# A change to a kernel

A Trainium2 kernel in Tile for eight cores. Each change is traced through the code before it is run; then its result is given, and at the end why.

## The inputs

From the reference program:

~~~python
kernel_name = 'mk_prb_d1_jaxref_r4_f01439'
_drawn_inputs = setup_float32
def setup_float32(seed: int=0):
    np.random.seed(seed)
    _w = jnp.asarray
    def _L0_attn_setup():
        import jax, jax.numpy as jnp
        import numpy as np
        D_MODEL = 256
        NUM_HEADS = 16
        D_K = D_MODEL // NUM_HEADS
        ROPE_THETA = 10000.0
        def _apply_rope(t):
            S, dk = (t.shape[-2], t.shape[-1])
            inv_freq = 1.0 / ROPE_THETA ** (jnp.arange(0, dk, 2) / dk)
            angles = jnp.outer(jnp.arange(S), inv_freq)
            cos = jnp.repeat(jnp.cos(angles), 2, axis=-1).astype(t.dtype)
            sin = jnp.repeat(jnp.sin(angles), 2, axis=-1).astype(t.dtype)
            t_even = t[..., 0::2]
            t_odd = t[..., 1::2]
            t_rot = jnp.stack([-t_odd, t_even], axis=-1).reshape(t.shape)
            return t * cos + t_rot * sin
        key = jax.random.key(0)
        kx, kq, kk, kv, ko = jax.random.split(key, 5)
        B, S = (4, 512)
        std = (2.0 / (D_MODEL + D_MODEL)) ** 0.5
        def w(k):
            return jax.random.truncated_normal(k, -3.0, 3.0, (D_MODEL, D_MODEL), jnp.float32) * std
        return {'x': jax.random.normal(kx, (B, S, D_MODEL), jnp.float32), 'Wq': w(kq), 'Wk': w(kk), 'Wv': w(kv), 'Wo': w(ko)}
    _L0_attn_in = _L0_attn_setup()
    def _L0_ffn_setup():
        import jax, jax.numpy as jnp
        import numpy as np
        B, S, H, E = (2, 512, 256, 16)
        key = jax.random.key(0)
        k0, k1, k2, k3 = jax.random.split(key, 4)
        tokens = jax.random.normal(k0, (B, S, H), dtype=jnp.float32)
        gate_w = jax.random.normal(k1, (E, H), dtype=jnp.float32) * H ** (-0.5)
        expert_w = jax.random.normal(k2, (E, H, H), dtype=jnp.float32) * H ** (-0.5)
        expert_b = jax.random.normal(k3, (E, H), dtype=jnp.float32) * 0.01
        return {'tokens': tokens, 'gate_w': gate_w, 'expert_w': expert_w, 'expert_b': expert_b}
    _L0_ffn_in = _L0_ffn_setup()
    _d = {'L0_attn_x': _L0_attn_in['x'], 'L0_attn_Wq': _L0_attn_in['Wq'], 'L0_attn_Wk': _L0_attn_in['Wk'], 'L0_attn_Wv': _L0_attn_in['Wv'], 'L0_attn_Wo': _L0_attn_in['Wo'], 'L0_ffn_gate_w': _L0_ffn_in['gate_w'], 'L0_ffn_expert_w': _L0_ffn_in['expert_w'], 'L0_ffn_expert_b': _L0_ffn_in['expert_b']}
    _x0 = _d['L0_attn_x']
    _d['L0_attn_x'] = jax.random.normal(jax.random.fold_in(jax.random.key(0), 1), (8, 1024, 256), dtype=_x0.dtype)
    del _x0
    return _d
def setup_float32(seed=0):
    import zlib
    import numpy as np
    out = dict(_drawn_inputs(seed))
    spreads = {}
    factors = {'L0_ffn_expert_b': 26.919}
    for name, (base, spread) in spreads.items():
        noise = np.random.default_rng([zlib.crc32(name.encode()), seed]).standard_normal(out[name].shape)
        drawn = base * np.exp(spread * noise) if base else spread * noise
        out[name] = jnp.asarray(drawn.astype(out[name].dtype))
    for name, factor in factors.items():
        out[name] = (out[name] * factor).astype(out[name].dtype)
    return out
def setup_inputs():
    return {k: jnp.asarray(v).astype(jnp.bfloat16) for k, v in setup_float32(0).items()}
~~~

## The kernel

This version passes the check below.

~~~python
import numpy as np
import concourse.bass as bass
from concourse import mybir
from contextlib import ExitStack
ACT = mybir.ActivationFunctionType
ALU = mybir.AluOpType
AX = mybir.AxisListType
BF = mybir.dt.bfloat16
F16 = mybir.dt.float16
F32 = mybir.dt.float32
U16 = mybir.dt.uint16
U32 = mybir.dt.uint32
I32 = mybir.dt.int32
CORES = ("core_a", "core_b", "hbm")
CAP = 192
NSLOT = 16 * CAP
PLAN = True
SAFE = 272.0
def input_shard_spec():
    return {"L0_attn_x": (CORES, None, None)}
def _consts():
    import ml_dtypes
    bf = ml_dtypes.bfloat16
    d = np.arange(16)
    inv = 1.0 / 10000.0 ** ((2 * (d // 2)) / 16.0)
    ang = np.arange(1024)[None, :] * inv[:, None]
    cos = np.cos(ang)
    sin = np.sin(ang) * np.where(d % 2 == 0, -1.0, 1.0)[:, None]
    tab = np.stack([np.tile(cos, (8, 1)), np.tile(sin, (8, 1)),
                    np.tile(cos * 0.25, (8, 1)), np.tile(sin * 0.25, (8, 1))], axis=1)
    tab = tab.reshape(128, 4, 4, 256).transpose(0, 2, 1, 3).astype(bf)
    p = np.arange(128)[:, None]
    m = np.arange(128)[None, :]
    head = p // 16 == np.arange(8)[None, :]
    cb = np.concatenate([
        np.eye(128),
        head.astype(float),
        head * 16.0,
        (p <= m).astype(float),
        (p < m).astype(float),
        np.broadcast_to(m % 16, (128, 128)),
        np.broadcast_to(np.arange(CAP)[None, :], (128, CAP)),
        np.where(m > p, -1e30, 0.0),
    ], axis=1).astype(bf)
    cf = np.concatenate([
        (p % 16 == m % 16).astype(float),
        head * 2.0,
        2.0 * (128 * np.arange(8)[None, :] + p),
        np.broadcast_to(np.arange(16)[None, :], (128, 16)),
        (p // 16 % 2 == np.arange(2)[None, :]).astype(float),
    ], axis=1).astype(np.float32)
    return tab, cb, cf
def kernel(tc, ins, outs):
    nc = tc.nc
    x_d = ins["L0_attn_x"][0].rearrange("(t p) d -> p t d", p=128)
    out = outs[0]
    tab_np, cb_np, cf_np = _consts()
    tab_d = nc.inline_tensor(tab_np, name="rope_tab")
    cb_d = nc.inline_tensor(cb_np, name="const_bf")
    cf_d = nc.inline_tensor(cf_np, name="const_f32")
    E = mybir.EngineType
    with ExitStack() as es:
        cst = es.enter_context(tc.sbuf_pool(name="cst", bufs=1))
        wk = es.enter_context(tc.sbuf_pool(name="wk", bufs=3))
        ptp = es.enter_context(tc.sbuf_pool(name="ptp", bufs=5))
        ps_s = es.enter_context(tc.psum_pool(name="ps_s", bufs=2))
        ps_v = es.enter_context(tc.psum_pool(name="ps_v", bufs=2))
        ps_m = es.enter_context(tc.psum_pool(name="ps_m", bufs=2))
        es.enter_context(tc.manual_schedule())
        V_, A_, P_, T_ = nc.vector, nc.scalar, nc.gpsimd, nc.tensor
        def misc(shape, dt):
            return ps_m.tile(shape, dt, name="m", tag="m")
        A_.preload_act_table_set("natural_log_exp_and_others")
        x = cst.tile([128, 8, 256], BF, name="x")
        xr = cst.tile([128, 8, 256], BF, name="xr")
        W = {}
        for nm in ("k", "q", "v", "o"):
            W[nm] = cst.tile([128, 2, 256], BF, name="w" + nm)
        cb = cst.tile([128, 848], BF, name="cb")
        tab = cst.tile([128, 4, 4, 256], BF, name="tab")
        cf = cst.tile([128, 162], F32, name="cf")
        gwT = cst.tile([128, 2, 16], BF, name="gwT")
        xT = cst.tile([128, 2, 1024], BF, name="xT")
        eb = cst.tile([1, 4096], BF, name="eb")
        ewT = cst.tile([128, 2, 4096], BF, name="ewT")
        y_d = nc.dram_tensor("y_rows", (NSLOT, 256), BF)
        def wsrc(nm):
            return ins["L0_attn_W" + nm].rearrange("(c p) o -> p c o", p=128)
        ld = nc.sync.dma_start
        ld(out=x[:, 0:2, :], in_=x_d[:, 0:2, :])
        ld(out=W["k"][:], in_=wsrc("k"))
        ld(out=W["q"][:], in_=wsrc("q"))
        ld(out=cb[:, 0:272], in_=cb_d[:, 0:272])
        ld(out=tab[:, 0], in_=tab_d[:, 0])
        ld(out=cf[:], in_=cf_d[:, :])
        ld(out=x[:, 2:8, :], in_=x_d[:, 2:8, :])
        ld(out=W["v"][:], in_=wsrc("v"))
        ld(out=tab[:, 1:4], in_=tab_d[:, 1:4])
        ld(out=cb[:, 272:848], in_=cb_d[:, 272:848])
        ld(out=W["o"][:], in_=wsrc("o"))
        ld(out=xr[:], in_=x_d)
        ld(out=eb[:], in_=ins["L0_ffn_expert_b"].rearrange("e d -> (e d)").unsqueeze(0))
        nc.sync.dma_start_transpose(out=xT[:], in_=ins["L0_attn_x"][0])
        nc.sync.dma_start_transpose(out=gwT[:], in_=ins["L0_ffn_gate_w"][:, :])
        for i in range(8):
            nc.sync.dma_start_transpose(out=ewT[:, :, 512 * i:512 * i + 512], in_=ins["L0_ffn_expert_w"].rearrange("e d h -> (e d) h")[512 * i:512 * i + 512, :])
        eye, blk, blk16, dmask, tri = cb[:, 0:128], cb[:, 128:136], cb[:, 136:144], cb[:, 144:272], cb[:, 272:400]
        mod16, colno, cmask = cb[:, 400:528], cb[:, 528:720], cb[:, 720:848]
        A16, blk2, tok2, iota16, par = cf[:, 0:128], cf[:, 128:136], cf[:, 136:144], cf[:, 144:160], cf[:, 160:162]
        eps = cst.tile([128, 1], F32, name="eps")
        V_.memset(eps[:], 1e-5)
        mhalf = cst.tile([128, 8], F32, name="mhalf")
        V_.memset(mhalf[:], -0.5)
        ones = cst.tile([128, 512], BF, name="ones")
        V_.memset(ones[:], 1.0)
        ind = cst.tile([128, 6], BF, name="ind")
        V_.memset(ind[:], 0.0)
        g = cst.tile([128, 4], F32, name="g")
        Q = cst.tile([128, 2, 1024], BF, name="Q")
        K = cst.tile([128, 2, 2, 1024], BF, name="K")
        V = cst.tile([128, 8, 16, 17], BF, name="V")
        pw = ps_v.tile([128, 512], F32, name="pv", tag="pv")
        def warm(n):
            for i in range(n):
                T_.matmul(pw[:], lhsT=ones[:, 0:128], rhs=ones[:], start=True, stop=True, skip_group_check=True)
        warm(10)
        for nm in ("k", "q"):
            Wr = cst.tile([128, 2, 256], BF, name="wr" + nm)
            src = W[nm][:].rearrange("p c (i two) -> p (c i) two", two=2)
            dst = Wr[:].rearrange("p c (i two) -> p (c i) two", two=2)
            P_.tensor_copy(out=dst[:, :, 0:1], in_=src[:, :, 1:2])
            P_.tensor_copy(out=dst[:, :, 1:2], in_=src[:, :, 0:1])
            W["r" + nm] = Wr
        st = cst.tile([128, 8, 6], F32, name="st")
        mv = cst.tile([128, 8, 2], F32, name="mv")
        rstd = cst.tile([128, 8], F32, name="rstd")
        lv = cst.tile([128, 8], F32, name="lv")
        xn = cst.tile([128, 8, 256], BF, name="xn")
        xnT = cst.tile([128, 1024, 2], BF, name="xnT")
        o_sb = cst.tile([128, 8, 256], BF, name="o_sb")
        y_sb = cst.tile([128, 8, 256], BF, name="y_sb")
        xm = cst.tile([128, 8, 256], F32, name="xm")
        def stats(ts):
            for t in ts:
                V_.bn_stats(out=st[:, t, :], in_=x[:, t, :])
                V_.bn_aggr(out=mv[:, t, :], in_=st[:, t, :])
            sl = slice(ts[0], ts[-1] + 1)
            if ts[0] == 0:
                A_.activation(lv[:, sl], mv[:, sl, 1], ACT.Ln, bias=eps[:])
                A_.activation(rstd[:, sl], lv[:, sl], ACT.Exp, scale=-0.5)
                return
            P_.tensor_scalar(out=lv[:, sl], in0=mv[:, sl, 1], scalar1=1e-5, scalar2=None, op0=ALU.add)
            P_.tensor_tensor(out=rstd[:, sl], in0=lv[:, sl], in1=mhalf[:, sl], op=ALU.pow)
        def norm(ts):
            for t in ts:
                V_.tensor_scalar(out=xn[:, t, :], in0=x[:, t, :], scalar1=mv[:, t, 0:1], scalar2=rstd[:, t:t + 1], op0=ALU.subtract, op1=ALU.mult)
        def flip(qr):
            p = misc([128, 2, 256], BF)
            for v in range(2):
                for c in range(2):
                    T_.transpose(p[:, c, 128 * v:128 * v + 128], xn[:, 2 * qr + v, 128 * c:128 * c + 128], eye)
            V_.tensor_copy(out=xnT[:, 256 * qr:256 * qr + 256, :].rearrange("p n c -> p c n"), in_=p[:])
        sqs, qraw = {}, {}
        def rope(qr, ki, c):
            nm = "kq"[ki]
            cs = slice(256 * qr, 256 * qr + 256)
            p = misc([128, 2, 256], F32)
            for b, w in enumerate((W[nm], W["r" + nm])):
                for ic in range(2):
                    T_.matmul(p[:, b, :], lhsT=w[:, ic, 128 * c:128 * c + 128], rhs=xnT[:, cs, ic], start=ic == 0, stop=ic == 1, skip_group_check=True)
            t12 = wk.tile([128, 2, 256], BF, name="t12")
            V_.tensor_tensor(out=t12[:], in0=p[:], in1=tab[:, qr, 2 * ki:2 * ki + 2, :], op=ALU.mult)
            if ki == 0:
                r = wk.tile([128, 256], BF, name="r")
                rv = r[:]
            else:
                if qr not in qraw:
                    qraw[qr] = wk.tile([128, 2, 256], BF, name="qraw")
                rv = qraw[qr][:, c, :]
            V_.tensor_tensor(out=rv, in0=t12[:, 0, :], in1=t12[:, 1, :], op=ALU.add)
            if qr not in sqs:
                sqs[qr] = wk.tile([128, 2, 2, 256], BF, name="sq")
            if ki == 0:
                for s_ in range(2):
                    if qr == 0:
                        A_.mul(K[:, s_, c, cs], rv, par[:, s_:s_ + 1])
                    else:
                        V_.tensor_scalar(out=K[:, s_, c, cs], in0=rv, scalar1=par[:, s_:s_ + 1], scalar2=None, op0=ALU.mult)
            if qr == 0 and ki == 1:
                A_.activation(sqs[qr][:, ki, c, :], rv, ACT.Square)
            else:
                P_.tensor_tensor(out=sqs[qr][:, ki, c, :], in0=rv, in1=rv, op=ALU.mult)
        def values(qr):
            p = misc([128, 2, 256], F32)
            for v in range(2):
                t = 2 * qr + v
                for ic in range(2):
                    T_.matmul(p[:, v, :], lhsT=xnT[:, 128 * t:128 * t + 128, ic], rhs=W["v"][:, ic, :], start=ic == 0, stop=ic == 1, skip_group_check=True)
            src = p[:].rearrange("p v (h d) -> p v h d", d=16)
            if qr <= 1:
                A_.copy(V[:, 2 * qr:2 * qr + 2, :, 0:16], src)
            else:
                V_.tensor_copy(out=V[:, 2 * qr:2 * qr + 2, :, 0:16], in_=src)
        def guard1(qr):
            p = misc([128, 2, 2, 16], F32)
            sq = sqs[qr]
            first = True
            for ki in range(2):
                for c in range(2):
                    for v in range(2):
                        T_.matmul(p[:, ki, v, 8 * c:8 * c + 8], lhsT=sq[:, ki, c, 128 * v:128 * v + 128], rhs=(blk, blk16)[ki],
                                  start=first, stop=(ki, c, v) == (1, 1, 1), skip_group_check=True)
                        first = False
            mx = wk.tile([128, 1], F32, name="mx")
            V_.tensor_reduce(out=mx[:], in_=p[:].rearrange("p a b c -> p (a b c)"), axis=AX.X, op=ALU.max)
            V_.tensor_scalar(out=ind[:, qr + 1:qr + 2], in0=mx[:], scalar1=SAFE, scalar2=indf[:, qr:qr + 1], op0=ALU.is_gt, op1=ALU.max)
            V_.tensor_copy(out=indf[:, qr + 1:qr + 2], in_=ind[:, qr + 1:qr + 2])
        def guard2(qr):
            p = misc([128, 1], F32)
            T_.matmul(p[:], lhsT=ones[:, 0:128], rhs=ind[:, qr + 1:qr + 2], start=True, stop=True)
            V_.tensor_scalar(out=g[:, qr:qr + 1], in0=p[:], scalar1=0.5, scalar2=None, op0=ALU.is_lt)
            V_.tensor_scalar(out=Q[:, :, 256 * qr:256 * qr + 256], in0=qraw[qr][:], scalar1=g[:, qr:qr + 1], scalar2=None, op0=ALU.mult)
        indf = cst.tile([128, 5], F32, name="indf")
        V_.memset(indf[:], 0.0)
        def hsj(h):
            return h % 2, h // 8, 32 * ((h % 8) // 2)
        class Unit:
            def __init__(self, qt0, heads, last=False):
                self.qt0, self.heads = qt0, heads
                self.pv = None
                self.kbs = [qt0, qt0 + 1] + list(range(qt0))
                self.n = {}
                self.pt = {}
                self.s = {}
            def scores(self, kb, fill=0):
                qs = max(self.qt0, kb)
                n = (self.qt0 + 2 - qs) * 128
                s = ps_s.tile([128, 2, 2, 256], F32, name="s", tag="s")
                while fill > 0:
                    w = min(fill, 512)
                    T_.matmul(s[:, 0].rearrange("p a n -> p (a n)")[:, 0:w], lhsT=ones[:, 0:128], rhs=ones[:, 0:w], start=True, stop=True, skip_group_check=True)
                    fill -= w
                for i in (0, 2, 1, 3):
                    s_, c, r = hsj(self.heads[i])
                    T_.matmul(s[:, i // 2, i % 2, 0:n], lhsT=K[r:r + 32, s_, c, 128 * kb:128 * kb + 128],
                              rhs=Q[r:r + 32, c, 128 * qs:128 * qs + n], start=True, stop=True, skip_group_check=True)
                self.s[kb] = s
            def exps(self, kb):
                qs = max(self.qt0, kb)
                n = (self.qt0 + 2 - qs) * 128
                s = self.s.pop(kb)
                pt = ptp.tile([128, 2, 2, 256], BF, name="pt", tag="pt")
                A_.activation(pt[:, :, :, 0:n], s[:, :, :, 0:n], ACT.Exp)
                self.pt[kb] = pt
            def mask(self, kb):
                if kb < self.qt0:
                    return None
                pt = self.pt[kb]
                if self.qt0 < 4:
                    P_.affine_select(out=pt[:, :, :, 0:128], in_=pt[:, :, :, 0:128], pattern=[[0, 2], [0, 2], [1, 128]],
                                     base=0, channel_multiplier=-1, compare_op=ALU.is_ge, fill=0.0)
                    return "pool"
                pm = pt[:].rearrange("p a b n -> p (a b) n")[:, :, 0:128]
                V_.tensor_tensor(out=pm, in0=pm, in1=dmask.unsqueeze(1).to_broadcast([128, 4, 128]), op=ALU.mult)
                return "dve"
            def pvs(self, kb):
                qs = max(self.qt0, kb)
                if self.pv is None:
                    self.pv = ps_v.tile([128, 2, 4, 17], F32, name="pv", tag="pv")
                pt = self.pt.pop(kb)
                for qt in range(qs, self.qt0 + 2):
                    for i, h in enumerate(self.heads):
                        T_.matmul(self.pv[:, qt - self.qt0, i, :], lhsT=pt[:, i // 2, i % 2, 128 * (qt - qs):128 * (qt - qs) + 128],
                                  rhs=V[:, kb, h, :], start=kb == self.kbs[0] and qt == qs and i == 0,
                                  stop=kb == self.kbs[-1] and qt == self.qt0 + 1 and i == 3, skip_group_check=True)
                if kb == self.kbs[-1]:
                    rec = wk.tile([128, 2, 4], F32, name="rec")
                    V_.reciprocal(rec[:], self.pv[:, :, :, 16])
                    ov = o_sb[:, self.qt0:self.qt0 + 2, 16 * self.heads[0]:16 * self.heads[0] + 64].rearrange("p t (h d) -> p t h d", d=16)
                    V_.tensor_tensor(out=ov, in0=self.pv[:, :, :, 0:16], in1=rec[:].unsqueeze(3).to_broadcast([128, 2, 4, 16]), op=ALU.mult)
        oTs = {}
        def fin1(t):
            p = misc([128, 2, 128], BF)
            for c in range(2):
                T_.transpose(p[:, c, :], o_sb[:, t, 128 * c:128 * c + 128], eye)
            oTs[t] = wk.tile([128, 2, 128], BF, name="oT", tag="oT%d" % (t % 2))
            V_.tensor_copy(out=oTs[t][:], in_=p[:])
        def fin2(t, k0=0, k1=5, pool=None):
            if k0 == 0:
                pos[t] = misc([128, 256], F32)
            po = pos[t]
            for k in range(k0, k1):
                if k == 0:
                    l, r = eye, xr[:, t, :]
                elif k < 3:
                    l, r = dg[t][:, k - 1, :], yg[:, k - 1, t, :]
                else:
                    l, r = oTs[t][:, k - 3, :], W["o"][:, k - 3, :]
                T_.matmul(po[:], lhsT=l, rhs=r, start=k == 0, stop=k == 4)
            if k1 == 5:
                V_.tensor_copy(out=y_sb[:, t, :], in_=po[:])
        pos, dg = {}, {}
        yg = cst.tile([128, 2, 8, 256], BF, name="yg")
        def diag(t):
            dg[t] = wk.tile([128, 2, 128], BF, name="dg")
            for k in range(2):
                V_.tensor_scalar(out=dg[t][:, k, :], in0=eye, scalar1=R["w2"][:, k, t:t + 1], scalar2=None, op0=ALU.mult)
        R = {}
        def tl(name, shape, dt):
            R[name] = cst.tile(shape, dt, name=name)
            return R[name]
        tl("S_sb", [128, 16], F32)
        def route1():
            pS = misc([128, 16], F32)
            for c in range(2):
                T_.matmul(pS[:], lhsT=ones[:, 0:128], rhs=gwT[:, c, :], start=c == 0, stop=c == 1)
            V_.tensor_copy(out=R["S_sb"][:], in_=pS[:])
        def route2():
            pl = misc([128, 8, 16], F32)
            for t in range(8):
                for c in range(2):
                    T_.matmul(pl[:, t, :], lhsT=xT[:, c, 128 * t:128 * t + 128], rhs=gwT[:, c, :], start=c == 0 and t == 0, stop=c == 1 and t == 7, skip_group_check=True)
            nrm, lg = tl("nrm", [128, 8, 16], F32), tl("lg", [128, 8, 16], F32)
            V_.tensor_tensor(out=nrm[:], in0=mv[:, :, 0:1].to_broadcast([128, 8, 16]), in1=R["S_sb"][:].unsqueeze(1).to_broadcast([128, 8, 16]), op=ALU.mult)
            V_.tensor_tensor(out=lg[:], in0=pl[:], in1=nrm[:], op=ALU.subtract)
            V_.tensor_tensor(out=lg[:], in0=lg[:], in1=rstd[:].unsqueeze(2).to_broadcast([128, 8, 16]), op=ALU.mult)
        def route3():
            lg = R["lg"]
            m8, i8 = tl("m8", [128, 8, 8], F32), tl("i8", [128, 8, 8], U32)
            for t in range(8):
                V_.max(out=m8[:, t, :], in_=lg[:, t, :])
                V_.max_index(out=i8[:, t, :], in_max=m8[:, t, :], in_values=lg[:, t, :])
        def route4():
            ef, OH, M = tl("ef", [128, 2, 8], F32), tl("OH", [128, 2, 8, 16], BF), tl("M", [128, 8, 16], BF)
            V_.tensor_copy(out=ef[:], in_=R["i8"][:, :, 0:2].rearrange("p t k -> p k t"))
            for k in range(2):
                V_.tensor_tensor(out=OH[:, k], in0=iota16.unsqueeze(1).to_broadcast([128, 8, 16]), in1=ef[:, k, :].unsqueeze(2).to_broadcast([128, 8, 16]), op=ALU.is_equal)
            V_.tensor_tensor(out=M[:], in0=OH[:, 0], in1=OH[:, 1], op=ALU.add)
        def route5(lo, hi):
            if lo == 0:
                R["pp"] = misc([128, 8, 16], F32)
            pp, M = R["pp"], R["M"]
            for t in range(lo, hi):
                for u in range(t + 1):
                    T_.matmul(pp[:, t, :], lhsT=tri if u == t else ones[:, 0:128], rhs=M[:, u, :], start=t == 0, stop=t == 7 and u == 7, skip_group_check=True)
        def route6():
            OH, ef, pp = R["OH"], R["ef"], R["pp"]
            rk = tl("rk", [128, 2, 8, 16], F32)
            for k in range(2):
                V_.tensor_tensor(out=rk[:, k], in0=pp[:], in1=OH[:, k], op=ALU.mult)
            rank, okm = tl("rank", [128, 2, 8], F32), tl("okm", [128, 2, 8], F32)
            V_.tensor_reduce(out=rank[:], in_=rk[:], axis=AX.X, op=ALU.add)
            V_.tensor_scalar(out=okm[:], in0=rank[:], scalar1=float(CAP), scalar2=None, op0=ALU.is_lt)
            slot, sd = tl("slot", [128, 2, 8], F32), tl("sd", [128, 2, 8], F32)
            V_.scalar_tensor_tensor(out=slot[:], in0=ef[:], scalar=float(CAP), in1=rank[:], op0=ALU.mult, op1=ALU.add)
            V_.scalar_tensor_tensor(out=sd[:], in0=slot[:], scalar=-4000.0, in1=okm[:], op0=ALU.add, op1=ALU.mult)
            si, li, lf = tl("si", [128, 2, 8], I32), tl("li", [128, 2, 2, 8], I32), tl("lf", [128, 2, 16], F32)
            V_.tensor_scalar(out=si[:], in0=sd[:], scalar1=4000.0, scalar2=None, op0=ALU.add)
            V_.tensor_scalar(out=li[:, 0], in0=si[:], scalar1=15, scalar2=None, op0=ALU.bitwise_and)
            V_.tensor_scalar(out=li[:, 1], in0=si[:], scalar1=4, scalar2=None, op0=ALU.logical_shift_right)
            V_.tensor_copy(out=lf[:], in_=li[:].rearrange("p a k t -> p a (k t)"))
        def route7(lo, hi):
            if lo == 0:
                R["pid"] = misc([128, CAP], F32)
            for kt in range(lo, hi):
                L = wk.tile([128, 128], BF, name="L")
                V_.tensor_scalar(out=L[:], in0=mod16, scalar1=R["lf"][:, 0, kt:kt + 1], scalar2=None, op0=ALU.is_equal)
                Rr = wk.tile([128, CAP], F16, name="Rr")
                V_.tensor_scalar(out=Rr[:], in0=colno, scalar1=R["lf"][:, 1, kt:kt + 1], scalar2=tok2[:, kt % 8:kt % 8 + 1], op0=ALU.is_equal, op1=ALU.mult)
                T_.matmul(R["pid"][:], lhsT=L[:], rhs=Rr[:], start=kt == 0, stop=kt == 15)
            if hi == 16:
                V_.tensor_copy(out=tl("ix", [128, CAP], U16)[:], in_=R["pid"][:])
        def route8():
            sc = tl("sc", [128, 2, 8], U32)
            V_.tensor_tensor(out=sc[:], in0=R["slot"][:], in1=R["okm"][:], op=ALU.mult)
        def route10():
            lg, m8 = R["lg"], R["m8"]
            ex, Z = tl("ex", [128, 8, 16], F32), tl("Z", [128, 2, 8], F32)
            V_.tensor_tensor(out=ex[:], in0=lg[:], in1=m8[:, :, 0:1].to_broadcast([128, 8, 16]), op=ALU.subtract)
            V_.tensor_tensor(out=Z[:, 1], in0=m8[:, :, 1], in1=m8[:, :, 0], op=ALU.subtract)
        def route11():
            ex, Z = R["ex"], R["Z"]
            A_.activation(ex[:], ex[:], ACT.Exp)
            A_.activation(Z[:, 1], Z[:, 1], ACT.Exp)
        def route12():
            ex, Z = R["ex"], R["Z"]
            w2, wf = tl("w2", [128, 2, 8], F32), tl("wf", [128, 2, 8], F32)
            V_.tensor_reduce(out=Z[:, 0], in_=ex[:], axis=AX.X, op=ALU.add)
            V_.reciprocal(wf[:, 0], Z[:, 0])
            V_.tensor_tensor(out=wf[:, 1], in0=wf[:, 0], in1=Z[:, 1], op=ALU.mult)
            V_.tensor_tensor(out=w2[:], in0=wf[:], in1=R["okm"][:], op=ALU.mult)
        xg = cst.tile([128, NSLOT, 2], BF, name="xg")
        def gather(i):
            P_.indirect_copy(xg[:, 512 * i:512 * i + 512, :], xnT[:], R["ix"][:, 32 * i:32 * i + 32], i_know_this_is_slow=True)
        def expert(m):
            p = misc([128, 256], F32)
            cuts = {0: ((0, 128, 0),), 1: ((0, 64, 0), (64, 128, 1)), 2: ((0, 128, 1),)}[m % 3]
            for lo, hi, de in cuts:
                e = 2 * (m // 3) + de
                for c in range(2):
                    T_.matmul(p[lo:hi, :], lhsT=xg[:, 128 * m + lo:128 * m + hi, c], rhs=ewT[:, c, 256 * e:256 * e + 256], start=c == 0, stop=False, skip_group_check=True)
                T_.matmul(p[lo:hi, :], lhsT=ones[0:1, 0:hi - lo], rhs=eb[0:1, 256 * e:256 * e + 256], start=False, stop=True, skip_group_check=True)
            if m % 3 == 0:
                R["yb"] = wk.tile([128, 3, 256], BF, name="yb")
            V_.tensor_scalar(out=R["yb"][:, m % 3, :], in0=p[:], scalar1=0.0, scalar2=None, op0=ALU.max)
            if m % 3 == 2:
                nc.sync.dma_start(out=y_d[128 * (m - 2):128 * (m + 1), :].rearrange("(i p) d -> p i d", p=128), in_=R["yb"][:])
        def pick(t, k):
            P_.indirect_dma_start(out=yg[:, k, t, :], out_offset=None, in_=y_d[:, :], in_offset=bass.IndirectOffsetOnAxis(ap=R["sc"][:, k, t:t + 1], axis=0))
        stats([0, 1])
        norm([0, 1])
        flip(0)
        warm(3)
        for c in range(2):
            rope(0, 0, c)
            warm(2)
            rope(0, 1, c)
            warm(2)
        values(0)
        warm(3)
        stats([2, 3])
        P_.memset(V[:, :, :, 16:17], 1.0)
        guard1(0)
        warm(3)
        norm([2, 3])
        guard2(0)
        warm(1)
        flip(1)
        warm(2)
        steps = []
        for ch in range(4):
            for h0 in (0, 4, 8, 12):
                u = Unit(2 * ch, [h0, h0 + 1, h0 + 2, h0 + 3])
                steps += [(u, kb) for kb in u.kbs]
        n = len(steps)
        cur = {"pe": 0.0, "dve": 0.0, "pool": 0.0, "act": 0.0}
        jobs = []
        def job(name, f, *a, dep=(), ph=(), cols=0, by=None, bank=False):
            jobs.append(dict(name=name, f=f, a=a, dep=dep, ph=ph, cols=cols, by=by, bank=bank))
        def q_jobs(qr, by):
            for ki, c in ((0, 0), (1, 0), (0, 1), (1, 1)):
                job("rope%d%d%d" % (qr, ki, c), rope, qr, ki, c, dep=("flip%d" % qr,), ph=(("pe", .53), ("dve", .85 if ki else 1.25), ("pool", .63)), cols=1024, by=by, bank=True)
            job("v%d" % qr, values, qr, dep=("flip%d" % qr,), ph=(("pe", .53), ("dve", .6) if qr > 1 else ("act", .48)), cols=1024, by=by, bank=True)
            job("ga%d" % qr, guard1, qr, dep=tuple("rope%d%d%d" % (qr, ki, c) for ki in range(2) for c in range(2)), ph=(("pe", .1), ("dve", .4)), by=by, bank=True)
            job("gb%d" % qr, guard2, qr, dep=("ga%d" % qr,), ph=(("pe", .02), ("dve", .4)), by=by, bank=True)
        def n_jobs(qr):
            ts = [2 * qr, 2 * qr + 1]
            job("st%d" % qr, stats, ts, ph=(("dve", .85), ("pool", 1.)))
            job("no%d" % qr, norm, ts, dep=("st%d" % qr,), ph=(("dve", .55),))
            job("flip%d" % qr, flip, qr, dep=("no%d" % qr,), ph=(("pe", .27), ("dve", .6)), cols=512, bank=True)
        q_jobs(1, 7)
        n_jobs(2)
        q_jobs(2, 23)
        n_jobs(3)
        job("r1", route1, ph=(("pe", .02), ("dve", .1)), bank=True)
        job("r2", route2, dep=("r1", "st3"), ph=(("pe", .45), ("dve", .7)), cols=256, bank=True)
        job("r3", route3, dep=("r2",), ph=(("dve", 1.4),))
        job("r4", route4, dep=("r3",), ph=(("dve", .8),))
        job("r10", route10, dep=("r3",), ph=(("dve", .3),))
        job("r5", route5, 0, 8, dep=("r4",), ph=(("pe", .95),), cols=576, bank="pp")
        job("r6", route6, dep=("r5",), ph=(("dve", 1.6),), bank="-pp")
        job("r11", route11, dep=("r10",), ph=(("act", .3),))
        for i in range(4):
            job("r7%d" % i, route7, 4 * i, 4 * i + 4, dep=("r6",) if i == 0 else ("r7%d" % (i - 1),), ph=(("dve", 1.6), ("pe", .4)) + ((("dve", .3),) if i == 3 else ()), cols=768, bank="pid" if i == 0 else ("-pid" if i == 3 else False))
        job("r8", route8, dep=("r6",), ph=(("dve", .1),))
        job("r12", route12, dep=("r11", "r6"), ph=(("dve", .4),))
        for i in range(6):
            job("ga_%d" % i, gather, i, dep=("r73", "flip3"), ph=(("pool", 2.95),))
        q_jobs(3, 47)
        for m in range(24):
            job("ex%d" % m, expert, m, dep=("ga_%d" % ((128 * m + 127) // 512),) + (("ex%d" % (m - 1),) if m else ()), ph=(("pe", .4 if m % 3 != 1 else .8), ("dve", .34)), cols=512 if m % 3 != 1 else 1024, bank=True)
        for t in range(8):
            for k in range(2):
                job("pk%d%d" % (t, k), pick, t, k, dep=("ex23", "st_y"), ph=(("pool", .96),))
        for t in range(6):
            job("di%d" % t, diag, t, dep=("r12", "pk%d0" % t), ph=(("dve", .3),))
            job("f1%d" % t, fin1, t, dep=("di%d" % t,), ph=(("pe", .13), ("dve", .34)), cols=256, bank=True)
            job("f2%d" % t, fin2, t, dep=("f1%d" % t, "pk%d1" % t, "ch%d" % (t // 2)), ph=(("pe", .66), ("dve", .34)), cols=1280, bank=True)
        for t in (6, 7):
            job("di%d" % t, diag, t, dep=("r12", "pk%d0" % t), ph=(("dve", .3),))
        SEM, S_T, PV_T = .15, .27, .22
        fin_t = {"flip1": 0.0, "st_y": 0.0}
        hold, banks = {}, [0.0, 0.0]
        exp_end, s_rdy, p_rdy, log = {-1: 0.0}, {}, {}, []
        def try_job(j, limit):
            if not all(d in fin_t for d in j["dep"]):
                return False
            t = max([fin_t[d] for d in j["dep"]] + [0.0])
            b = None
            if j["bank"] and str(j["bank"])[0] != "-":
                b = min((x for x in (0, 1) if x not in hold.values()), key=lambda x: banks[x], default=None)
                if b is None:
                    return False
                t = max(t, banks[b])
            c2, tt = dict(cur), t
            for k, (e, d) in enumerate(j["ph"]):
                start = max(c2[e], tt)
                if start - c2[e] > .3 and k == 0 and start > limit - .5 * d:
                    return False
                c2[e] = start + d
                tt = c2[e] + SEM
                if e == "pe" and c2[e] > limit + .1:
                    return False
                if e == "act" and start > limit - .2:
                    return False
                if e == "dve" and start > limit + .3:
                    return False
                if e == "pool" and start > limit + 1.0:
                    return False
            cur.update(c2)
            if isinstance(j["bank"], str):
                if j["bank"][0] == "-":
                    banks[hold.pop(j["bank"][1:])] = tt
                else:
                    hold[j["bank"]] = b
            elif b is not None:
                banks[b] = tt
            fin_t[j["name"]] = tt
            if j["name"] == "ex23":
                fin_t["st_y"] = tt + 2.5
            return True
        def run_jobs(limit, until=None):
            out = []
            while True:
                for j in jobs:
                    if try_job(j, limit):
                        jobs.remove(j)
                        out.append(j)
                        j["f"](*j["a"])
                        break
                else:
                    if until is None or until in fin_t:
                        return out
                    limit += .3
                if until is not None and until in fin_t:
                    return out
        need = {0: None, 8: "gb1", 24: "gb2", 48: "gb3"}
        def emit_scores(i):
            u, kb = steps[i]
            if need.get(i):
                log.append((i, "force", [j["name"] for j in run_jobs(cur["pe"], need[i])]))
                cur["pe"] = max(cur["pe"], fin_t[need[i]])
            w = .5 if kb == u.qt0 + 1 else 1.0
            u.scores(kb, 0)
            cur["pe"] = max(cur["pe"], exp_end.get(i - 2, 0) + SEM) + S_T * w
            s_rdy[i] = cur["pe"] + SEM
        emit_scores(0)
        for i in range(n + 2):
            if i + 1 < n:
                emit_scores(i + 1)
            if i < n:
                u, kb = steps[i]
                u.exps(kb)
                cur["act"] = max(cur["act"], s_rdy[i]) + (.478 if kb == u.qt0 + 1 else .904)
                exp_end[i] = cur["act"]
            if 1 <= i <= n:
                u, kb = steps[i - 1]
                p_rdy[i - 1] = exp_end[i - 1] + SEM
                e = u.mask(kb)
                if e:
                    cur[e] = max(cur[e], p_rdy[i - 1]) + (.34 if e == "dve" else .58)
                    p_rdy[i - 1] = cur[e] + SEM
            if i < n:
                log.append((i, round(cur["act"], 2), round(cur["pe"], 2), round(cur["dve"], 2), round(cur["pool"], 2), [j["name"] for j in run_jobs(exp_end[i])]))
            if i >= 2:
                u, kb = steps[i - 2]
                u.pvs(kb)
                cur["pe"] = max(cur["pe"], p_rdy[i - 2]) + PV_T
                if kb == u.kbs[-1]:
                    cur["dve"] = max(cur["dve"], cur["pe"] + SEM) + .34
                    if u.heads[0] == 12:
                        fin_t["ch%d" % (u.qt0 // 2)] = cur["dve"] + SEM
        if PLAN:
            for l in log:
                print("P", l)
            print("P left", [j["name"] for j in jobs])
        for j in jobs:
            j["f"](*j["a"])
        for t in (6, 7):
            fin1(t)
        for t in (6, 7):
            fin2(t)
        every = cst.tile([128, 8, 8, 256], BF, name="every")
        with tc.collective(replica_groups=[list(range(8))], shared_outs=[every[:]], sems=1) as cc:
            (recv,) = cc.sems
            inc = cc.remote_dma_broadcast_einops(every[:].rearrange("p r t d -> p r (t d)"), y_sb[:].rearrange("p t d -> p (t d)"), remote_sem=recv, repeat="R p f -> S p R f")
            cc.wait_inc(recv, inc, acquire=[every[:]])
        for r in range(8):
            nc.sync.dma_start(out=out[r].rearrange("(t p) d -> p t d", p=128), in_=every[:, r])
~~~

## The check

Each version is built for the chip and then run in the instruction-level simulator with its race detector on. The run must end, and the outputs must be finite and agree with the reference within bounds. A version can fail by a data race, a semaphore race, a deadlock, NaN or inf, wrong values, a read of memory that it has not written, or a refusal by the build. The simulator fills memory that was never written with NaN and refuses most reads of bytes that still belong to an earlier tile. Tile gives a tile its slot at its first write; tiles of one tag take their slots in the order in which the code first writes them, while other ready work may be reordered; a deadlock over slots is found when the kernel is built.

## Change 1, to the kernel above

~~~diff
--- before.py
+++ after.py
@@ -256,7 +256,7 @@
                 if kb < self.qt0:
                     return None
                 pt = self.pt[kb]
-                if self.qt0 < 4:
+                if self.qt0 == 2 or (self.qt0 == 0 and kb == 0):
                     P_.affine_select(out=pt[:, :, :, 0:128], in_=pt[:, :, :, 0:128], pattern=[[0, 2], [0, 2], [1, 128]],
                                      base=0, channel_multiplier=-1, compare_op=ALU.is_ge, fill=0.0)
                     return "pool"
@@ -359,15 +359,17 @@
             V_.tensor_scalar(out=li[:, 0], in0=si[:], scalar1=15, scalar2=None, op0=ALU.bitwise_and)
             V_.tensor_scalar(out=li[:, 1], in0=si[:], scalar1=4, scalar2=None, op0=ALU.logical_shift_right)
             V_.tensor_copy(out=lf[:], in_=li[:].rearrange("p a k t -> p a (k t)"))
+        Lt = cst.tile([128, 16, 128], BF, name="Lt")
+        Rt = cst.tile([128, 16, CAP], F16, name="Rt")
         def route7(lo, hi):
+            for kt in range(lo, hi):
+                V_.tensor_scalar(out=Lt[:, kt, :], in0=mod16, scalar1=R["lf"][:, 0, kt:kt + 1], scalar2=None, op0=ALU.is_equal)
+                V_.tensor_scalar(out=Rt[:, kt, :], in0=colno, scalar1=R["lf"][:, 1, kt:kt + 1], scalar2=tok2[:, kt % 8:kt % 8 + 1], op0=ALU.is_equal, op1=ALU.mult)
+        def route7p(lo, hi):
             if lo == 0:
                 R["pid"] = misc([128, CAP], F32)
             for kt in range(lo, hi):
-                L = wk.tile([128, 128], BF, name="L")
-                V_.tensor_scalar(out=L[:], in0=mod16, scalar1=R["lf"][:, 0, kt:kt + 1], scalar2=None, op0=ALU.is_equal)
-                Rr = wk.tile([128, CAP], F16, name="Rr")
-                V_.tensor_scalar(out=Rr[:], in0=colno, scalar1=R["lf"][:, 1, kt:kt + 1], scalar2=tok2[:, kt % 8:kt % 8 + 1], op0=ALU.is_equal, op1=ALU.mult)
-                T_.matmul(R["pid"][:], lhsT=L[:], rhs=Rr[:], start=kt == 0, stop=kt == 15)
+                T_.matmul(R["pid"][:], lhsT=Lt[:, kt, :], rhs=Rt[:, kt, :], start=kt == 0, stop=kt == 15)
             if hi == 16:
                 V_.tensor_copy(out=tl("ix", [128, CAP], U16)[:], in_=R["pid"][:])
         def route8():
@@ -460,12 +462,15 @@
         job("r5", route5, 0, 8, dep=("r4",), ph=(("pe", .95),), cols=576, bank="pp")
         job("r6", route6, dep=("r5",), ph=(("dve", 1.6),), bank="-pp")
         job("r11", route11, dep=("r10",), ph=(("act", .3),))
+        for i in range(8):
+            job("r7%d" % i, route7, 2 * i, 2 * i + 2, dep=("r6",), ph=(("dve", .7),))
         for i in range(4):
-            job("r7%d" % i, route7, 4 * i, 4 * i + 4, dep=("r6",) if i == 0 else ("r7%d" % (i - 1),), ph=(("dve", 1.6), ("pe", .4)) + ((("dve", .3),) if i == 3 else ()), cols=768, bank="pid" if i == 0 else ("-pid" if i == 3 else False))
+            job("p7%d" % i, route7p, 4 * i, 4 * i + 4, dep=("r7%d" % (2 * i), "r7%d" % (2 * i + 1)) + (("p7%d" % (i - 1),) if i else ()),
+                ph=(("pe", .4),) + ((("dve", .3),) if i == 3 else ()), cols=768, bank="pid" if i == 0 else ("-pid" if i == 3 else False))
         job("r8", route8, dep=("r6",), ph=(("dve", .1),))
         job("r12", route12, dep=("r11", "r6"), ph=(("dve", .4),))
         for i in range(6):
-            job("ga_%d" % i, gather, i, dep=("r73", "flip3"), ph=(("pool", 2.95),))
+            job("ga_%d" % i, gather, i, dep=("p73", "flip3"), ph=(("pool", 2.95),))
         q_jobs(3, 47)
         for m in range(24):
             job("ex%d" % m, expert, m, dep=("ga_%d" % ((128 * m + 127) // 512),) + (("ex%d" % (m - 1),) if m else ()), ph=(("pe", .4 if m % 3 != 1 else .8), ("dve", .34)), cols=512 if m % 3 != 1 else 1024, bank=True)
@@ -499,13 +504,13 @@
                     return False
                 c2[e] = start + d
                 tt = c2[e] + SEM
-                if e == "pe" and c2[e] > limit + .1:
+                if e == "pe" and c2[e] > limit + .3:
                     return False
-                if e == "act" and start > limit - .2:
+                if e == "act" and start > limit + .3:
                     return False
                 if e == "dve" and start > limit + .3:
                     return False
-                if e == "pool" and start > limit + 1.0:
+                if e == "pool" and k == 0 and start > limit + 1.0:
                     return False
             cur.update(c2)
             if isinstance(j["bank"], str):
@@ -520,26 +525,37 @@
                 fin_t["st_y"] = tt + 2.5
             return True
         def run_jobs(limit, until=None):
-            out = []
+            out, only = [], None
+            if until is not None:
+                until = [u_ for u_ in until if u_ not in fin_t]
+                deps = {j["name"]: j["dep"] for j in jobs}
+                only, todo = set(), list(until)
+                while todo:
+                    d = todo.pop()
+                    if d in deps and d not in only:
+                        only.add(d)
+                        todo += deps[d]
             while True:
                 for j in jobs:
+                    if only is not None and j["name"] not in only:
+                        continue
                     if try_job(j, limit):
                         jobs.remove(j)
                         out.append(j)
                         j["f"](*j["a"])
                         break
                 else:
-                    if until is None or until in fin_t:
+                    if until is None:
                         return out
                     limit += .3
-                if until is not None and until in fin_t:
+                if until is not None and all(u_ in fin_t for u_ in until):
                     return out
-        need = {0: None, 8: "gb1", 24: "gb2", 48: "gb3"}
+        need = {8: ("gb1", "v1"), 24: ("gb2", "v2"), 48: ("gb3", "v3")}
         def emit_scores(i):
             u, kb = steps[i]
             if need.get(i):
                 log.append((i, "force", [j["name"] for j in run_jobs(cur["pe"], need[i])]))
-                cur["pe"] = max(cur["pe"], fin_t[need[i]])
+                cur["pe"] = max(cur["pe"], fin_t[need[i][0]])
             w = .5 if kb == u.qt0 + 1 else 1.0
             u.scores(kb, 0)
             cur["pe"] = max(cur["pe"], exp_end.get(i - 2, 0) + SEM) + S_T * w
~~~

### Trace

1. The diff, hunk by hunk.
 - `mask`: the Pool path now covers `qt0 == 2` and the pair (0, 0). The unit with `qt0` 0 and `kb` 1 moves to the DVE multiply by `dmask`. Touches `pt`.
 - `route7`: split into DVE writes of new tiles `Lt` and `Rt`, and `route7p` with the matmuls into `R["pid"]` (tag `m`) and the copy to `ix`. `wk` tiles `L` and `Rr` go.
 - Jobs: `r70`..`r77`, `p70`..`p73`; gathers depend on `p73`.
 - `try_job`: PE limit +.3, ACT limit +.3, Pool limit only at phase 0.
 - `run_jobs`: `until` becomes a tuple, with a dependency closure `only`. `need` adds `v1`, `v2`, `v3`.

2. Mask. For `qt0` 0 and `kb` 1, `qs` is 1 and n is (2-1)*128 = 128. `exps` writes `pt[:, :, :, 0:128]`, and `pm` is `[:, :, 0:128]` of the (a b) view, so 4 x 128 written columns and no more. `dmask` is `cb[:, 144:272]`, built as `p <= m`; `affine_select` keeps m - p >= 0, the same set. Could `dmask` be unwritten this early? `ld(out=cb[:, 0:272], ...)` covers it and is traced before any unit. Could inf times 0 give NaN? Keys in the diagonal block belong to the same two tiles that `guard1(0)` bounds with `SAFE`, and `Q` is zeroed by `g` otherwise. The operands are bf16 in SBUF on VectorE, both starting at partition 0. `pvs` of step i-1 is traced one iteration after this mask, so it reads masked data. `mask` returns "dve" and `cur` has that key.

3. `Lt` and `Rt`. Writers: `r7i` covers kt 2i and 2i+1. r70: 0,1. r71: 2,3. r76: 12,13. r77: 14,15. Readers: `p7i` covers 4i..4i+3 and depends on r7(2i) and r7(2i+1). p70 reads 0..3 after r70 and r71; p72 reads 8..11 after r74 and r75; p73 reads 12..15 after r76 and r77. Every slice is written under its own index before it is read. The order p70, p71, p72, p73 is forced by the `p7%d` dependency, so `start=kt == 0` is first and `stop=kt == 15` last. All `r7*` depend on `r6`, which creates `lf`. The operand dtypes, BF and F16, are those the removed lines gave the matmul; both are 2-byte, at even addresses.

4. Space. `Lt` is 16*128*2 = 4096 bytes, `Rt` is 16*192*2 = 6144. Removed: 3*(256+384) = 1920. Growth is 8320. Large `cst` tiles: `every` 32768, `ewT` 16384, `xg` 12288, four of 8192 beyond these (`tab`, `eb`, `K`, `yg`), `xm` 8192, and ten of about 4096 plus `V` 4352 and the weights 6144. With constants and routing tiles this is near 155000. `wk` without `L` and `Rr` is about 23500 and `ptp` 10240. The new total is near 199000 bytes, against the about 208 KiB that the Trainium skill's SBUF page gives as usable. The gap is about 13 KiB, so no byte count is needed. PSUM is unchanged: 4 + 2 + 2 banks.

5. Does `pid` starve tag `m`? Two slots exist. `r5` holds "pp", `r6` pops it; `p70` depends on r70, r71 and hence on `r6`, so "pp" is gone before "pid" enters. At most one slot is held, and every other `misc` tile is written and read inside one job. A next tile waits only for a reader already traced. In the leftover loop list order puts p70..p73 together. No cycle follows.

6. Slots in `wk`. Three `sq` and `qraw` slots serve qr 0..3: the fourth needs the qr 0 readers `guard1(0)` and `guard2(0)`, traced in the prologue. `s` (2), `pt` (5) and `pv` (2) are rotated by unchanged code: s of i+1 needs `exps(i-1)`, already traced.
 The open one is `dg` with three slots: could `di3` be traced before `f20`, so that VectorE waits on a PE instruction behind later VectorE work? `di3` needs `pk30`, five picks of .96 after `pk01`, about 4.8 in model time, with its DVE start at most `limit` + .3. At a late step `cur["pe"]` stands near exp_end[i] - .904 + .15 + .27, that is limit - .48. Adding .66 gives limit + .18, inside the new + .3. `f20` is therefore accepted within a step or two of `pk01`; one f1 and f2 per two steps keeps up with two picks (1.92 against 1.81). The looser PE limit helps here. The model cannot be replayed exactly by hand, so a small doubt remains.

7. `run_jobs` with a tuple. At i = 8, `until` is the unfinished part of ("gb1", "v1"). Closure: gb1, ga1, four rope1 jobs, v1; `flip1` is in `fin_t`. At 24 the closure adds st2, no2, flip2; at 48, st3, no3, flip3. Can the loop spin for ever? Each failure adds .3 to `limit`, every time test loosens with it, and one bank is always free by step 5. An empty `until` gives `all([])` true after one pass, so it returns. `fin_t[need[i][0]]` is a gb name, then present. Step counts are 8, 24 and 48 (4*2, 4*4, 4*6), so the keys match the chunks, and index 0 makes `need.get` return None.

8. Does restricting to `only` skip something a forced job reads? `guard1(2)` reads `indf[:, 2]`, from ga1, forced at 8. `route2` needs `mv` and `rstd` for all t but of the stats jobs depends only on `st3`; st2 precedes it in the list with identical phases, and is forced at 24. `V` of each chunk is now forced before the scores, so `pvs` cannot meet an unwritten part.

9. Implicit orders. `pick` reads `R["sc"]` without naming `r8`; `r8` needs .1 of DVE after `r6` and precedes the experts in the list, so it goes before `ex23`. `fin1(t)` does not name `ch`: f14 needs `pk40`, nine picks after `st_y`. Gathers alone take 6*2.95 = 17.7 after `p73`, while chunk 2's units end near 39 in ACT time (5.5 + 12.8 + 20). Even with p73 near 18, f14 comes near 48 or later. That holds with a margin of several units.

10. ACT limit. A later start admits `values(1)` and `route11` behind `exps(i)`. Their producers are traced earlier, so ScalarE only waits on older work. The removed Pool limit at later phases likewise alters only trace order.

11. Weighing. No fault was found on the printed lines. The riskiest new access is `Lt[:, kt, :]` and `Rt[:, kt, :]` in `route7p`, closed by `dep=("r7%d" % (2 * i), "r7%d" % (2 * i + 1))`. The residual risk is a slot cycle over `dg` under a reordered plan. A pass is expected.

Verdict before the run: it passes the check (chance of passing: 83 in 100).

### Result

The version passed the check.

## Why change 1 passed

A near version read memory that it had not written, or went out of bounds:

~~~text
concourse.bass_interp.WorkerFailure: Worker process crashed during simulation: 1 (exit code 1), 2 (exit code 1), 3 (exit code 1), 4 (exit code 1), 5 (exit code 1), 6 (exit code 1), 7 (exit code 1), 8 (exit code 1)
Worker 1 raised RuntimeError: Attempt to read data for sbuf tensor V_162 (id: 26) accessed memory that's partially uninitialized
(The other workers' errors are in this exception's `raised`, and on stderr.)
~~~

From that version to this one (the hunks that bear on the fault; 2 others are left out):

~~~diff
--- before.py
+++ after.py
@@ -502,9 +507,9 @@
                 if e == "pe" and c2[e] > limit + .3:
                     return False
-                if e == "act" and start > limit - .2:
+                if e == "act" and start > limit + .3:
                     return False
                 if e == "dve" and start > limit + .3:
                     return False
-                if e == "pool" and start > limit + 1.0:
+                if e == "pool" and k == 0 and start > limit + 1.0:
                     return False
             cur.update(c2)
@@ -523,6 +528,7 @@
             out, only = [], None
             if until is not None:
+                until = [u_ for u_ in until if u_ not in fin_t]
                 deps = {j["name"]: j["dep"] for j in jobs}
-                only, todo = set(), [until]
+                only, todo = set(), list(until)
                 while todo:
                     d = todo.pop()
@@ -540,15 +546,15 @@
                         break
                 else:
-                    if until is None or until in fin_t:
+                    if until is None:
                         return out
                     limit += .3
-                if until is not None and until in fin_t:
+                if until is not None and all(u_ in fin_t for u_ in until):
                     return out
-        need = {0: None, 8: "gb1", 24: "gb2", 48: "gb3"}
+        need = {8: ("gb1", "v1"), 24: ("gb2", "v2"), 48: ("gb3", "v3")}
         def emit_scores(i):
             u, kb = steps[i]
             if need.get(i):
                 log.append((i, "force", [j["name"] for j in run_jobs(cur["pe"], need[i])]))
-                cur["pe"] = max(cur["pe"], fin_t[need[i]])
+                cur["pe"] = max(cur["pe"], fin_t[need[i][0]])
             w = .5 if kb == u.qt0 + 1 else 1.0
             u.scores(kb, 0)
~~~

`pvs` reads `V[:, kb, h, :]`, but no dependency puts `values` ahead of it. What keeps this right is `need = {8: ("gb1", "v1"), 24: ("gb2", "v2"), 48: ("gb3", "v3")}`: each `values` job is emitted before its chunk's scores.

The near version forced only `gb1`. Its closure `only` held `gb1`, `ga1` and the rope jobs, so the forced call skipped `v1`. The ordinary calls refused it as well. They run with `limit` equal to `exp_end[i]`, which is `cur["act"]`, and `v1` has an ACT phase, so `start > limit - .2` is always true. `v1` was therefore left to `for j in jobs` after all units, and `pvs` of `kb` 2 met unwritten rows.

That fits the message, "sbuf tensor V_162 … partially uninitialized". It names the tensor but not the slice, so rows 2 and 3 are likely the ones.

The limit `+ .3` also lets ordinary calls take `v1`; which of the two edits would suffice alone is not run. In the kernel before change 1 the forced call had no filter, and `v1` stands before `ga1` in the list, so it could be taken as `limit` rose.

The deciding rule comes from the code; the message confirms the unwritten read.

On a chip. No chip run of this version is shown, and a pass in the simulator leaves that open.

The trace in hindsight. Step 8 saw one guard: "`V` of each chunk is now forced before the scores"; with the limit `+ .3`, ordinary calls can take `v1` too.

Step 4 is false in "ten of about 4096". Eight tiles have 4096 bytes (`x`, `xr`, `xT`, `Q`, `xn`, `xnT`, `o_sb`, `y_sb`), nine with `Lt`; the total near 199000 still holds.

Step 10 saw that the limit admits `values(1)`, but not that the old test refused it in every ordinary call.

Step 9 rests on a guess, "p73 near 18". The pass settles the doubt over `dg` in step 6 for this version, since a deadlock over slots is found when the kernel is built.

To carry over. When a forced emission is narrowed to a dependency closure, check every job whose output the next phase reads but which no `dep` names, and test whether the ordinary time limits could ever accept that job.
